# A change to a kernel

A Trainium2 kernel in raw Bass. Each change is traced through the code before it is run; then its result is given, and at the end why.

## The inputs

The reference program's inputs, by name, type and shape:

~~~text
x: float32 [8, 256, 128]
ctx_1024: float32 [8, 256, 128]
g_xattn: float32 [2]
g_ffn: float32 [2]
L0_xattn_Wq: float32 [128, 128]
L0_xattn_bq: float32 [128]
L0_xattn_Wk: float32 [128, 128]
L0_xattn_bk: float32 [128]
L0_xattn_Wv: float32 [128, 128]
L0_xattn_bv: float32 [128]
L0_xattn_Wo: float32 [128, 128]
L0_xattn_bo: float32 [128]
L0_ffn_integration_weight: float32 [128]
L0_ffn_mu: float32 [128]
L0_ffn_router_w1: float32 [128, 32]
L0_ffn_router_b1: float32 [32]
L0_ffn_router_w2: float32 [32, 8]
L0_ffn_router_b2: float32 [8]
L0_ffn_halt_w1: float32 [128, 32]
L0_ffn_halt_b1: float32 [32]
L0_ffn_halt_w2: float32 [32, 1]
L0_ffn_halt_b2: float32 [1]
L0_ffn_expert_w1: float32 [8, 256, 64]
L0_ffn_expert_b1: float32 [8, 64]
L0_ffn_expert_w2: float32 [8, 64, 384]
L0_ffn_expert_b2: float32 [8, 384]
L0_ffn_shared_w1: float32 [256, 64]
L0_ffn_shared_b1: float32 [64]
L0_ffn_shared_w2: float32 [64, 384]
L0_ffn_shared_b2: float32 [384]
L0_ffn_shared_weight: float32 []
L0_ffn_refine_w1: float32 [128, 256]
L0_ffn_refine_b1: float32 [256]
L0_ffn_refine_w2: float32 [256, 128]
L0_ffn_refine_b2: float32 [128]
L1_ffn_Wr: float32 [128, 8]
L1_ffn_br: float32 [8]
L1_ffn_W1: float32 [8, 128, 512]
L1_ffn_b1: float32 [8, 512]
L1_ffn_W2: float32 [8, 128, 512]
L1_ffn_b2: float32 [8, 512]
L1_ffn_W3: float32 [8, 512, 128]
L1_ffn_b3: float32 [8, 128]
~~~

## The kernel

This version passes the check below. Parts that the changes do not touch are left out, as marked.

~~~python
from contextlib import ExitStack
import concourse.bass as bass
from concourse import mybir
F32 = mybir.dt.float32
F32R = mybir.dt.float32r
BF16 = mybir.dt.bfloat16
U32 = mybir.dt.uint32
U16 = mybir.dt.uint16
I32 = mybir.dt.int32
F8 = mybir.dt.float8e4
ALU = mybir.AluOpType
ACT = mybir.ActivationFunctionType
AX = mybir.AxisListType
B, S, D = 8, 256, 128
T = B * S
P = 128
NT = T // P
CH = 512
NC = T // CH
TC = CH // P
BC = CH // S
H, HD = 16, 8
PAIRS = H // 2
GROUPS = H // 4
PAIR_AFTER = (0, 2, 4, 6, 8, 10, 12, 14)
MAXIMA_AFTER = (1, 9)
LEAD = PAIRS + 4
ROWS = 6 * HD
EPS = 1e-5
E = 8
HID = 64
DT = 0.1
FF = 512
MT = FF // P
ONE_BF16 = 0x3F80
CAP = 40.0
REGION = T
BLOCKS = (2 * T + E * (P - 1)) // P
SLOTS = (E - 1) * REGION + BLOCKS * P
ROW = D + 2
WCOLS = 2 * FF + MT * D + 2 * MT
B1_AT, B2_AT, W3_AT = 2 * FF, 2 * FF + MT, 2 * FF + 2 * MT
W_BUFS, X_BUFS = 4, 8
AHEAD = 3
GR = 2 * TC
class Chain:
    def __init__(self, engine, semaphore):
        self.engine, self.semaphore, self.n = engine, semaphore, 0
    def then(self, instruction):
        instruction.then_inc(self.semaphore, 1)
        self.n += 1
    def wait(self):
        self.engine.wait_ge(self.semaphore, self.n)
def flamingo(nc, a, out):
    ctx = ExitStack()
    with ctx:
        def sb(name, shape, dt=F32):
            return ctx.enter_context(nc.sbuf_tensor(name, shape, dt))
        def sem(name):
            return ctx.enter_context(nc.semaphore(name))
        x = sb("x", [P, NT, D])
        xn = sb("xn", [P, NT, D])
        xT = sb("xT", [P, T])
        ident = sb("ident", [P, P])
        identb = sb("identb", [P, P], BF16)
        stats = sb("stats", [P, NT, 6])
        meanvar = sb("meanvar", [P, NT, 2])
        rstd = sb("rstd", [P, NT])
        minus_half = sb("minus_half", [P, NT])
        gates = sb("gates", [P, 4])
        tg = sb("tg", [P, 4])
        rw1 = sb("rw1", [P, 32])
        rw2 = sb("rw2", [32, E])
        rb1 = sb("rb1", [32, 1])
        rb2 = sb("rb2", [P, E])
        ew1 = sb("ew1", [P, 2, E * HID])
        eb1 = sb("eb1", [P, 4])
        ew2 = sb("ew2", [P, 4, 3 * D])
        eb2 = sb("eb2", [P, 3 * D])
        choice_rows = sb("choice_rows", [P, 6])
        eb2_parts = sb("eb2_parts", [P, 2, 3 * D], BF16)
        eb2_rows = sb("eb2_rows", [P, 2, 3 * D], BF16)
# ... lines 83 to 97 left out
        def sa(name, shape, dt=F32):
            return stage_a.enter_context(nc.sbuf_tensor(name, shape, dt))
# ... lines 100 to 108 left out
        rest = sa("rest", [P, 2, CH])
        parts = sa("parts", [P, NC, 2, 3, CH], BF16)
        qs = sa("qs", [P, PAIRS, T], BF16)
        ks = sa("ks", [P, PAIRS, T], BF16)
        v_all = xT[:].rearrange("p (t h d) -> p t h d", h=H, d=HD)
        v_aug = sa("v_aug", [P, BC, 2, H, 32])
        probs = sa("probs", [P, 2, 4, 2, S])
        negmax = sa("negmax", [P, PAIRS, 2, 2])
        max_parts = sa("max_parts", [P, 2, 2, 2, 2, 4], BF16)
        maxT = sa("maxT", [16, 2, S], BF16)
        sumsT = sa("sumsT", [P, CH // 32, 32])
        recip = sa("recip", [P, CH // 32, 2])
# ... lines 121 to 124 left out
        def sm(name, shape, dt=F32):
            return stage_b.enter_context(nc.sbuf_tensor(name, shape, dt))
# ... lines 127 to 154 left out
        def sc(name, shape, dt=F32):
            return stage_c.enter_context(nc.sbuf_tensor(name, shape, dt))
# ... lines 157 to 168 left out
        before, ones = route_b[:, 0:P], route_b[:, P:2 * P]
# ... lines 170 to 208 left out
        stacked = nc.dram_tensor("stacked", [2, D, 6, T], BF16).ap()
        sorted_x = nc.dram_tensor("sorted_x", [SLOTS, ROW], F32).ap()
        sorted_y = nc.dram_tensor("sorted_y", [2 * T + SLOTS, D], F32).ap()
        psum = ctx.enter_context(nc.psum_tensor("psum", [P, 8, CH], F32))
        bank = [psum[:, i, :] for i in range(8)]
# ... lines 214 to 217 left out
        for b in range(B):
            for h in range(H):
                slots.append(("head", b, h))
                if h in MAXIMA_AFTER and b + 1 < B:
                    slots.append(("max", b + 1, MAXIMA_AFTER.index(h)))
        slot_of = {what: n for n, what in enumerate(slots)}
# ... lines 224 to 237 left out
        v_ready = sem("v_ready")
        parts_ready = sem("parts_ready")
        stacked_out = [sem(f"stacked_out{c}") for c in range(NC)]
        stacks_in = [sem(f"stacks_in{c}") for c in range(NC)]
        key_ones = sem("key_ones")
        v_aug_ready = sem("v_aug_ready")
        s1_ready = sem("s1_ready")
        max_done = sem("max_done")
        max_parts_ready = sem("max_parts_ready")
        max_rows_in = [sem(f"max_rows_in{half}") for half in range(2)]
# ... lines 248 to 251 left out
        y_psum = sem("y_psum")
        x1_ready = sem("x1_ready")
        dve_step = sem("dve_step")
        pool_step = sem("pool_step")
# ... lines 256 to 332 left out
        N_CONSTS = 9
        N_WEIGHTS = 23
        N_SMALL2 = 8
        block = ctx.enter_context(nc.Block())
        def chunk(c):
            return slice(c * CH, (c + 1) * CH)
        ROUTE_AT = (5, 7)
        RANK_AT = NT * E
        TOTAL_AT = RANK_AT + NC * GR * E
        READS = tuple((step, c) for c in range(NC) for step in ("choose", "slots"))
        def gate_use(it, c):
            return (4 + 3 * it) * c + 4 * NC * it
        @block.sync
        def _(sp):
            xv = a["x"].rearrange("(t p) f -> p t f", p=P)
            sp.dma_start(x[:, 0:TC, :], xv[:, 0:TC, :]).then_inc(x_in[0], 16)
            for dst, src in ((ident, a["ident"]), (wqT, a["wqT"]), (wkT, a["wkT"]), (wvT, a["wvT"])):
                sp.dma_start(dst[:], src).then_inc(consts_in, 16)
            sp.dma_start(ctxT[:], a["ctxT"]).then_inc(ctx_in, 16)
            for c in range(1, NC):
                sp.dma_start(x[:, c * TC:(c + 1) * TC, :], xv[:, c * TC:(c + 1) * TC, :]).then_inc(x_in[c], 16)
            for dst, src in ((rw1, "rw1"), (rw2, "rw2"), (rb1, "rb1"), (ew1, "ew1"), (eb1, "eb1"), (ew2, "ew2"), (eb2, "eb2"),
                             (choice_rows, "choice_rows"), (sw1, "sw1"), (sb1, "sb1"), (sw2, "sw2"), (sb2, "sb2"), (hw2, "hw2"),
                             (mu, "mu"), (iota24, "iota24"), (fw1, "fw1"), (fb1, "fb1"), (fw2, "fw2")):
                sp.dma_start(dst[:], a[src]).then_inc(weights_in, 16)
            for dst, src in ((rb2, "rb2"), (hb2, "hb2"), (iw, "iw"), (fb2, "fb2")):
                sp.dma_start(dst[:], a[src].partition_broadcast(P)).then_inc(weights_in, 16)
            sp.dma_start(shared_w[:, 0:1], a["shared_w"].partition_broadcast(P)).then_inc(weights_in, 16)
            for h in range(2):
                sp.dma_start(ks[64 * h + ROWS:64 * h + ROWS + 2, :, :].bitcast(U16), a["key_ones"].rearrange("r (p n) -> r p n", p=PAIRS)).then_inc(key_ones, 16)
            def stack_out(c):
                sp.wait_ge(parts_ready, c + 1)
                pc = parts[:, c]
                for s, r0, r1, lo in ((0, 0, 3, 0), (0, 3, 4, 2), (0, 4, 6, 1)):
                    sp.dma_start(stacked[s, :, r0:r1, chunk(c)], pc[:, s, lo:lo + r1 - r0, :]).then_inc(stacked_out[c], 16)
                for r0, r1, part in ((0, 3, 2), (3, 5, 1), (5, 6, 0)):
                    sp.dma_start(stacked[1, :, r0:r1, chunk(c)],
                                 pc[:, 1, part:part + 1, :].to_broadcast([P, r1 - r0, CH])).then_inc(stacked_out[c], 16)
            def stack_in(c):
                sp.wait_ge(stacked_out[c], 96)
                for h in range(2):
                    rows = slice(64 * h, 64 * h + ROWS)
                    view = stacked.rearrange("s (p a d) r n -> s a (d r) p n", a=2, d=HD)
                    sp.dma_start(qs[rows, :, chunk(c)], view[0, h, :, :, chunk(c)]).then_inc(stacks_in[c], 16)
                    sp.dma_start(ks[rows, :, chunk(c)], view[1, h, :, :, chunk(c)]).then_inc(stacks_in[c], 16)
            def place_maxima(b, half):
                sp.wait_ge(exp_done, slot_of["max", b, half] + 1)
                for h in range(2):
                    for r in range(2):
                        row = 64 * h + ROWS + r
                        sp.dma_start(qs[row:row + 1, 4 * half:4 * half + 4, b * S:(b + 1) * S],
                                     maxT[8 * h + 4 * r:8 * h + 4 * r + 4, half, :]).then_inc(max_rows_in[half], 16)
# ... lines 385 to 398 left out
            for b in range(3, B):
                place_maxima(b, 0)
                place_maxima(b, 1)
            sp.wait_ge(x1_ready, B)
            sp.dma_start(choice_sel.bitcast(U16), a["choice_sel"]).then_inc(selectors_in, 16)
            sp.dma_start(weight_sel, a["weight_sel"]).then_inc(selectors_in, 16)
# ... lines 405 to 409 left out
            for c in range(NC):
                sp.dma_start(ctxm[:, c * TC:(c + 1) * TC, :], cv[:, c * TC:(c + 1) * TC, :]).then_inc(ctx2_in, 16)
            for dst, src in ((wr[:], a["wr"]), (br[:], a["br"].partition_broadcast(P)), (b3[:], a["b3"]), (iota8[:], a["iota8"]),
                             (route_f[:], a["route_f"]), (route_b[:].bitcast(U16), a["route_b"]), (seen[:, 0, :].bitcast(U16), a["seen0"]),
                             (xp[:, :, :, D:D + 1].rearrange("p t k o -> p (t k) o").bitcast(U32), a["home"])):
                sp.dma_start(dst, src, allow_slow_non_contiguous=True).then_inc(small2_in, 16)
            sp.wait_ge(table_ready, 1)
            def load_weights(j):
                expert = sp.value_load(table[0:1, j, 0:1], min_val=0, max_val=E - 1)
                w = a["wall"][bass.ds(expert, 1)].rearrange("o p n -> (o p) n")
                if j >= W_BUFS:
                    sp.wait_ge(gated_ready, MT * (j - W_BUFS + 1))
                sp.dma_start(wb[:, j % W_BUFS, 0:W3_AT], w[:, 0:W3_AT]).then_inc(w_in[j % W_BUFS], 16)
                if j >= W_BUFS:
                    sp.wait_ge(down_psum, j - W_BUFS + 1)
                sp.dma_start(wb[:, j % W_BUFS, W3_AT:], w[:, W3_AT:]).then_inc(w3_in[j % W_BUFS], 16)
            def load_rows(j):
                start = sp.value_load(table[0:1, j, 1:2], min_val=0, max_val=SLOTS - P)
                if j >= X_BUFS:
                    sp.wait_ge(yb_out[j % X_BUFS], 16 * (j // X_BUFS))
                sp.dma_start(xb[:, j % X_BUFS, :], sorted_x[bass.ds(start, P), :]).then_inc(xb_in[j % X_BUFS], 16)
# ... lines 431 to 453 left out
        def _(pool):
            steps = Chain(pool, pool_step)
            steps.then(nc.gpsimd.memset(minus_half[:], -0.5))
            def rstd_of_chunk(norm, c):
                pool.wait_ge(stats_ready, NC * norm + c + 1)
                r = rstd[:, c * TC:(c + 1) * TC]
                steps.then(nc.gpsimd.tensor_scalar(r, meanvar[:, c * TC:(c + 1) * TC, 1], EPS, None, ALU.add))
                steps.wait()
                nc.gpsimd.tensor_tensor(r, r, minus_half[:, 0:TC], ALU.pow).then_inc(rstd_ready, 1)
            def rstd_of(norm):
                for c in range(NC):
                    rstd_of_chunk(norm, c)
            def rstd_of_first():
                for c in range(NC):
                    rstd_of_chunk(0, c)
# ... lines 469 to 475 left out
            def add_output_bias():
                pool.wait_ge(bo_gated, 1)
                pool.wait_ge(parts_ready, NC)
                for c in range(NC):
                    pool.wait_ge(xn_ready, c + 1)
                    xc = x[:, c * TC:(c + 1) * TC, :]
                    nc.gpsimd.tensor_tensor(xc, xc, bo[:].rearrange("p (o f) -> p o f", o=1).to_broadcast([P, TC, D]), ALU.add).then_inc(xb_ready, 1)
# ... lines 483 to 504 left out
            for b in range(B):
# ... lines 506 to 509 left out
                for s in range(2):
                    dst = v_aug[:, b % BC].rearrange("p k (g a j) c -> p (k g) a j c", a=2, j=4)
                    src = v_all[:, 2 * b:2 * b + 2].rearrange("p t (g a j) d -> p (t g) a j d", a=2, j=4)
                    nc.gpsimd.tensor_copy(dst[:, :, s, :, 16 * s:16 * s + HD], src[:, :, s]).then_inc(v_aug_ready, 1)
                if b == 1:
                    add_output_bias()
                    scale_weights()
                if b > BC and b % BC == 0:
                    rstd_of_chunk(1, b // BC - 2)
            rstd_of_chunk(1, NC - 2)
# ... lines 520 to 537 left out
            def send_rows(c, groups):
                pool.wait_ge(slots_ready, c + 1)
                pool.wait_ge(weighed, c + 1)
                pool.wait_ge(second_rows, c + 1)
                pool.wait_ge(xn_ready, 3 * NC + c + 1)
                pool.wait_ge(small2_in, 16 * N_SMALL2)
                pool.wait_ge(slots_cleared, 16)
                for g in groups:
                    t, k = c * TC + g // 2, g % 2
                    nc.gpsimd.indirect_dma_start(sorted_x, bass.IndirectOffsetOnAxis(ap=slot[:, 2 * t + k:2 * t + k + 1], axis=0),
                                                 xp[:, t, k, :], None).then_inc(rows_out[c], 16)
# ... lines 549 to 561 left out
        def _(act):
            for dst, src in ((qk_bias, a["qk_bias"]), (gates, a["gates"]), (bv, a["bv"].partition_broadcast(P)),
                             (bo, a["bo"].partition_broadcast(P)), (wo, a["wo"])):
                act.dma_start(dst[:], src).then_inc(consts_in, 16)
            act.wait_ge(consts_in, 16 * N_CONSTS)
            nc.scalar.activation(tg[:], gates[:], ACT.Tanh).then_inc(tg_ready, 1)
            for c in range(NC):
# ... lines 569 to 571 left out
                for s in range(2):
# ... lines 573 to 575 left out
                    nc.scalar.activation(qk[:, s, :], ps[:], ACT.Identity, bias=qk_bias[:, s:s + 1]).then_inc(qk_high, 1)
                    nc.scalar.activation(parts[:, c, s, 2, :], ps[:], ACT.Identity, bias=qk_bias[:, s:s + 1]).then_inc(qk_high, 1)
            for n, (what, b, h) in enumerate(slots):
                act.wait_ge(s2_ready, n + 1)
# ... lines 580 to 583 left out
                else:
                    g = GROUPS * b + h // 4
                    if h % 4 == 0 and g >= 2:
                        act.wait_ge(pv_done, g - 1)
                    nc.scalar.activation(probs[:, g % 2, h % 4, :, :], s2[n % 2].rearrange("p (k q) -> p k q", k=2), ACT.Exp,
                                         scale=float(HD) ** -0.5).then_inc(exp_done, 1)
            act.wait_ge(weights_in, 16 * N_WEIGHTS)
            for c in range(NC):
                act.wait_ge(xT_psum, NC + c + 1)
                nc.scalar.copy(xT[:, chunk(c)], bank[c][:]).then_inc(xT_ready, 1)
            act.wait_ge(x1_ready, B)
            for c in range(NC):
                act.wait_ge(router_psum, c + 1)
# ... lines 597 to 603 left out
            for n in range(0, 8 * NC, 2):
                k, j, c = n % 8 // 4, n % 4, n // 8
                act.wait_ge(chosen_psum, n + 1)
                nc.scalar.activation(chosen[:, k, j, c, :], bank[4 + n % 4][:], ACT.Copy, saturate=False).then_inc(chosen_ready, 1)
            for n in range(2 * NC):
                act.wait_ge(weight_psum, n + 1)
                nc.scalar.copy(weight[:, n % 2, n // 2, :], bank[n % 4][:]).then_inc(weight_ready, 1)
            steps = Chain(act, act_step)
            def gelus(it, c):
                n = NC * it + c
                for j in range(4):
                    e = 4 * n + j
                    act.wait_ge(hidden_psum, 5 * n + j + 1)
                    if e >= 2:
                        act.wait_ge(masked_first, e - 1)
                        act.wait_ge(masked_second, e - 1)
                    nc.scalar.activation(unmasked[:, e % 2, :], bank[(5 * n + j) % 2][:], ACT.Gelu, bias=eb1[:, j:j + 1]).then_inc(gelu_done, 1)
                act.wait_ge(hidden_psum, 5 * n + 5)
                nc.scalar.activation(shared_h[:, c, :], bank[(5 * n + 4) % 2][0:96, :], ACT.Gelu, bias=sb1[:, 0:1]).then_inc(gelu_done, 1)
            def softplus(it, c):
                for k in range(3):
                    u = 3 * (NC * it + c) + k
                    act.wait_ge(capped_ready, u + 1)
                    t = soft[:, k, c % 2, :]
                    steps.then(nc.scalar.activation(t, t, ACT.Exp))
                    steps.wait()
                    nc.scalar.activation(t, t, ACT.Ln, bias=1.0).then_inc(ln_done, 1)
            def sigmoids(it, c):
                n = NC * it + c
                if n:
                    act.wait_ge(state_ready, n)
                outs = [(halt, hb2[:, 0:1])] + [(sig_g[:, k, :], sb2[:, 2:3] if k == 0 else 0.0) for k in range(3)]
                if it:
                    outs += [(sig_a[:, k, :], sb2[:, 0:1] if k == 0 else 0.0) for k in range(3)]
                for i, (dst, bias) in enumerate(outs):
                    w = gate_use(it, c) + i
                    act.wait_ge(gate_psum, w + 1)
                    nc.scalar.activation(dst[:] if i == 0 else dst, bank[5 + w % 3][:], ACT.Sigmoid, bias=bias).then_inc(sigmoid_done, 1)
            for it in range(2):
                for c in range(NC):
# ... lines 644 to 648 left out
            for c in range(NC):
                for m in range(2):
                    act.wait_ge(refine_psum, 2 * c + m + 1)
                    if c >= 1 and m == 0:
                        act.wait_ge(refined_psum, c)
                    nc.scalar.activation(w2t[:, m, :], bank[m][:], ACT.Gelu, bias=fb1[:, m:m + 1]).then_inc(refine_h_ready, 1)
# ... lines 655 to 657 left out
            def copy_xT3(c):
                act.wait_ge(xT_psum, 3 * NC + c + 1)
                nc.scalar.copy(xT[:, chunk(c)], bank[6][:]).then_inc(xT_ready, 1)
                tc = slice(c * TC, (c + 1) * TC)
                nc.scalar.copy(xp[:, tc, 1, 0:D], xp[:, tc, 0, 0:D]).then_inc(second_rows, 1)
            def second_weights(c):
                act.wait_ge(gap2_ready, c + 1)
                tc = slice(c * TC, (c + 1) * TC)
                nc.scalar.activation(w_top[:, tc, 1], gap2[:, tc], ACT.Exp).then_inc(w2nd_ready, 1)
# ... lines 667 to 690 left out
            def copy_rowsT(j):
                act.wait_ge(xbT_psum, j + 1)
                if j >= 2:
                    act.wait_ge(up2_psum, j - 1)
                nc.scalar.copy(xbT[:, j % 2, :], bank[6 + j % 2][:, 0:P]).then_inc(xbT_ready, 1)
# ... lines 696 to 707 left out
        def _(dve):
            steps = Chain(dve, dve_step)
            def layer_norm_stats(c):
                for t in range(c * TC, (c + 1) * TC):
                    steps.then(nc.vector.bn_stats(stats[:, t, :], x[:, t, :]))
                steps.wait()
                for t in range(c * TC, (c + 1) * TC):
                    last = nc.vector.bn_aggr(meanvar[:, t, :], stats[:, t, :])
                last.then_inc(stats_ready, 1)
            def layer_norm_apply(c, n):
                dve.wait_ge(rstd_ready, n)
                for t in range(c * TC, (c + 1) * TC):
                    last = nc.vector.tensor_scalar(xn[:, t, :], x[:, t, :], meanvar[:, t, 0:1], rstd[:, t:t + 1],
                                                   ALU.subtract, ALU.mult)
                last.then_inc(xn_ready, 1)
            def layer_norm_rows(c):
                dve.wait_ge(rstd_ready, 3 * NC + c + 1)
                for t in range(c * TC, (c + 1) * TC):
                    last = nc.vector.tensor_scalar(xp[:, t, 0, 0:D], x[:, t, :], meanvar[:, t, 0:1], rstd[:, t:t + 1],
                                                   ALU.subtract, ALU.mult)
                last.then_inc(xn_ready, 1)
# ... lines 729 to 735 left out
            dve.wait_ge(consts_in, 16 * N_CONSTS)
            steps.then(nc.vector.tensor_copy(identb[:], ident[:]))
            dve.wait_ge(tg_ready, 1)
            nc.vector.tensor_scalar(bo[:], bo[:], tg[:, 0:1], None, ALU.mult).then_inc(bo_gated, 1)
            for c in range(NC):
# ... lines 741 to 744 left out
                for s in range(2):
                    pc = parts[:, c, s]
                    dve.wait_ge(qk_high, 4 * c + 2 * s + 2)
                    nc.vector.tensor_tensor(rest[:, s, :], qk[:, s, :], pc[:, 2, :], ALU.subtract).then_inc(qk_used, 1)
# ... lines 749 to 752 left out
                    if s == 0:
                        steps.then(last)
                last.then_inc(parts_ready, 1)
            def maxima(b, p):
                n = PAIRS * b + p
                dve.wait_ge(s1_ready, n + 1)
                i = s1[n % 2][0]
                nc.vector.tensor_reduce(negmax[:, p].rearrange("p h q -> p (h q)"), psum[:, i:i + 2, :].rearrange("p h (q k) -> p (h q) k", q=2),
                                        AX.X, ALU.max, negate=True).then_inc(max_done, 1)
            def split_maxima(b, half):
                dve.wait_ge(max_done, PAIRS * b + 4 * half + 4)
                if b:
                    dve.wait_ge(s2_ready, slot_of["max", b - 1, half] + 1)
                high, low = (max_parts[:, half, :, :, r, :] for r in range(2))
                exact = negmax[:, 4 * half:4 * half + 4].rearrange("p c h q -> p q h c")
                steps.then(nc.vector.tensor_copy(high, exact))
                steps.wait()
                nc.vector.tensor_tensor(low, exact, high, ALU.subtract).then_inc(max_parts_ready, 1)
# ... lines 771 to 783 left out
            def residual(b):
                dve.wait_ge(y_psum, b + 1)
                if b % BC == 0:
                    dve.wait_ge(xb_ready, b // BC + 1)
                xb = x[:, 2 * b:2 * b + 2, :].rearrange("p t f -> p (t f)")
                nc.vector.scalar_tensor_tensor(xb, o[b % 2][:, 0:2 * D], tg[:, 0:1], xb, ALU.mult, ALU.add).then_inc(x1_ready, 1)
            def maxima_of(n):
                if n < B * PAIRS:
                    b, p = n // PAIRS, n % PAIRS
                    maxima(b, p)
                    if p % 4 == 3:
                        split_maxima(b, p // 4)
            for n in range(LEAD):
                maxima_of(n)
            for b in range(B):
                for p in range(PAIRS):
                    if p == 2 and b > 0:
                        normalise(b - 1)
                    if p == 5 and b > 0:
                        residual(b - 1)
                    if b > 1 and b % BC == 1:
                        if p == 3:
                            dve.wait_ge(x1_ready, b - 1)
                            layer_norm_stats(b // BC - 1)
                        if p == 6:
                            layer_norm_apply(b // BC - 1, NC + b // BC)
                    maxima_of(PAIRS * b + LEAD + p)
            normalise(B - 1)
            residual(B - 1)
            dve.wait_ge(x1_ready, B)
            layer_norm_stats(NC - 1)
            layer_norm_apply(NC - 1, 2 * NC)
# ... lines 816 to 848 left out
            for n in range(1, 8 * NC, 2):
                k, j, c = n % 8 // 4, n % 4, n // 8
                dve.wait_ge(chosen_psum, n + 1)
                nc.vector.tensor_copy(chosen[:, k, j, c, :], bank[4 + n % 4][:], saturate=False).then_inc(routeT32_ready, 1)
            dve.wait_ge(chosen_ready, 4 * NC)
            dve.wait_ge(weight_psum, 2 * NC)
            def mask_first(it, c):
                for j in range(4):
                    e = 4 * (NC * it + c) + j
                    dve.wait_ge(gelu_done, 5 * (NC * it + c) + j + 1)
                    nc.vector.tensor_tensor(hidden[:, 0, j, c, :], unmasked[:, e % 2, :], chosen[:, 0, j, c, :], ALU.mult).then_inc(masked_first, 1)
            def softplus(it, c):
                def capped(k):
                    u = 3 * (NC * it + c) + k
                    dve.wait_ge(soft_psum, u + 1)
                    nc.vector.tensor_scalar(soft[:, k, c % 2, :], bank[2 + u % 3][:], sb2[:, 1:2] if k == 0 else 0.0, CAP,
                                            ALU.add, ALU.min).then_inc(capped_ready, 1)
                def uncapped(k):
                    u = 3 * (NC * it + c) + k
                    dve.wait_ge(ln_done, u + 1)
                    t = soft[:, k, c % 2, :]
                    nc.vector.scalar_tensor_tensor(t, bank[2 + u % 3][:], sb2[:, 1:2] if k == 0 else 0.0, t, ALU.add, ALU.max).then_inc(soft_done, 1)
# ... lines 871 to 876 left out
            def scale_first(c):
                s = [soft[:, k, c % 2, :] for k in range(3)]
                dve.wait_ge(soft_done, 3 * c + 3)
                steps.then(nc.vector.tensor_scalar(s[0], s[0], shared_w[:, 2:3], None, ALU.mult))
                steps.then(nc.vector.tensor_tensor(s[1], s[1], weight[:, 0, c, :], ALU.mult))
                steps.then(nc.vector.tensor_tensor(s[2], s[2], weight[:, 1, c, :], ALU.mult))
# ... lines 883 to 906 left out
            def scale_second(c):
                dve.wait_ge(soft_done, 3 * (NC + c) + 3)
                for k in range(3):
                    sk = soft[:, k, c % 2, :]
                    steps.then(nc.vector.scalar_tensor_tensor(sk, xT[:, chunk(c)], mu[:, 0:1], sk, ALU.subtract, ALU.mult))
# ... lines 912 to 955 left out
            def fuse(b):
                dve.wait_ge(exp2_done, b + 1)
                steps.then(nc.vector.reciprocal(sums2[:, b, :], sums2[:, b, :]))
                steps.wait()
                steps.then(nc.vector.tensor_scalar(sums2[:, b, :], sums2[:, b, :], tg[:, 1:2], None, ALU.mult))
                steps.wait()
                dve.wait_ge(fused_psum, b + 1)
                for q in range(2):
                    xt = x[:, 2 * b + q, :]
                    last = nc.vector.scalar_tensor_tensor(xt, bank[4 + b % 2][:, q * D:(q + 1) * D], sums2[:, b, q:q + 1], xt, ALU.mult, ALU.add)
                last.then_inc(x3_ready, 1)
# ... lines 967 to 990 left out
            def weights_of(c):
                tc = slice(c * TC, (c + 1) * TC)
                first, second, exps = xp[:, tc, 0, D + 1], xp[:, tc, 1, D + 1], w_top[:, tc, 1]
                dve.wait_ge(w2nd_ready, c + 1)
                steps.then(nc.vector.tensor_scalar(gap2[:, tc], exps, 1.0, None, ALU.add))
                steps.wait()
                steps.then(nc.vector.reciprocal(gap2[:, tc], gap2[:, tc]))
                steps.wait()
                nc.vector.tensor_scalar(first, gap2[:, tc], tg[:, 3:4], None, ALU.mult)
                nc.vector.scalar_tensor_tensor(second, gap2[:, tc], tg[:, 3:4], exps, ALU.mult, ALU.mult).then_inc(weighed, 1)
            def slots_of(c):
                dve.wait_ge(rank_psum, c + 1)
                ranks = bank[7][:, RANK_AT + c * GR * E:RANK_AT + (c + 1) * GR * E].rearrange("p (g e) -> p g e", e=E)
                nc.vector.tensor_tensor(place[:], ranks, is_top[:, c * TC:(c + 1) * TC, :, :].rearrange("p t k e -> p (t k) e"),
                                        ALU.mult).then_inc(counts_read, 1)
                dve.wait_ge(counts_read, READS.index(("slots", c)) + 1)
                steps.then(nc.vector.tensor_reduce(slot_f[:, c * GR:(c + 1) * GR], place[:], AX.X, ALU.add))
                steps.wait()
                nc.vector.tensor_copy(slot[:, c * GR:(c + 1) * GR], slot_f[:, c * GR:(c + 1) * GR]).then_inc(slots_ready, 1)
            for b in range(B + 2):
                if b < B:
                    dve.wait_ge(scores_psum, b + 1)
                    nc.vector.tensor_reduce(negmax2[:, b, :], bank[b % 2][:].rearrange("p (q k) -> p q k", q=2), AX.X, ALU.max,
                                            negate=True).then_inc(negmax2_ready, 1)
                if b > 1:
                    fuse(b - 2)
                    if b % BC == 1:
                        dve.wait_ge(x3_ready, b - 1)
                        layer_norm_stats(b // BC - 1)
                    if b % BC == 0 and b > BC:
                        layer_norm_rows(b // BC - 2)
                if b in (5, 7, 9):
# ... lines 1023 to 1063 left out
            def keep_result(j):
                dve.wait_ge(down_psum, j + 1)
                if j >= X_BUFS:
                    dve.wait_ge(yb_out[j % X_BUFS], 16 * (j // X_BUFS))
                nc.vector.tensor_scalar(yb[:, j % X_BUFS, :], bank[4 + j % 2][:, 0:D], xb[:, j % X_BUFS, D + 1:ROW], None, ALU.mult).then_inc(yb_ready, 1)
# ... lines 1069 to 1088 left out
        def _(pe):
            pe.wait_ge(consts_in, 16 * N_CONSTS)
            for c in range(NC):
# ... lines 1092 to 1095 left out
                    pe.wait_ge(v_ready, c - 1)
                for t in range(TC):
                    last = nc.tensor.transpose(bk[0][:, t * P:(t + 1) * P], xn[:, c * TC + t, :], ident[:])
                last.then_inc(xT_psum, 1)
                if c == 0:
                    pe.wait_ge(ctx_in, 16)
                nc.tensor.matmul(bk[2][:], wkT[:], ctxT[:, chunk(c)], start=True, stop=True)
                for t in range(TC):
                    n = (c * TC + t) * P
                    nc.tensor.matmul(bk[3][:, t * D:(t + 1) * D], ctxT[:, n:n + P], wvT[:], start=True, stop=True)
                pe.wait_ge(xT_ready, c + 1)
                nc.tensor.matmul(bk[1][:], wqT[:], xT[:, chunk(c)], start=True, stop=True).then_inc(qkv_psum, 1)
            def scores_by_query(b, p):
                n = PAIRS * b + p
                if n >= 2:
                    pe.wait_ge(max_done, n - 1)
                for q in range(2):
                    for h in range(2):
                        last = nc.tensor.matmul(bank[s1[n % 2][h]][:, q * S:(q + 1) * S],
                                                qs[64 * h:64 * h + ROWS, p, b * S + q * P:b * S + (q + 1) * P],
                                                ks[64 * h:64 * h + ROWS, p, b * S:(b + 1) * S], start=True, stop=True)
                last.then_inc(s1_ready, 1)
            def transpose_maxima(b, half):
                n = slot_of["max", b, half]
                pe.wait_ge(max_parts_ready, 2 * b + half + 1)
                if n >= 2:
                    pe.wait_ge(exp_done, n - 1)
                for q in range(2):
                    last = nc.tensor.transpose(s2[n % 2].bitcast(BF16)[0:16, q * P:(q + 1) * P],
                                               max_parts[:, half, q].rearrange("p h r c -> p (h r c)"), identb[:])
                last.then_inc(s2_ready, 1)
            def scores_by_key(b, h):
                n = slot_of["head", b, h]
                if h % 8 == 0:
                    pe.wait_ge(max_rows_in[h // 8], 64 * (b + 1))
                if n >= 2:
                    pe.wait_ge(exp_done, n - 1)
                rows = slice(64 * (h % 2), 64 * (h % 2) + ROWS + 2)
                for k in range(2):
                    last = nc.tensor.matmul(s2[n % 2][:, k * S:(k + 1) * S],
                                            ks[rows, h // 2, b * S + k * P:b * S + (k + 1) * P],
                                            qs[rows, h // 2, b * S:(b + 1) * S], start=True, stop=True)
                last.then_inc(s2_ready, 1)
            def weigh_values(b, g):
                pe.wait_ge(exp_done, slot_of["head", b, 4 * g + 3] + 1)
                if g == 0:
                    pe.wait_ge(v_aug_ready, 2 * b + 2)
                    if b >= 2:
                        pe.wait_ge(x1_ready, b - 1)
                for k in range(2):
                    for j in range(4):
                        last = nc.tensor.matmul(o[b % 2][32 * j:32 * j + 32, (g // 2) * S:(g // 2 + 1) * S],
                                                v_aug[:, b % BC, k, 4 * g + j, :], probs[:, g % 2, j, k, :],
                                                start=(g % 2 == 0 and k == 0), stop=(g % 2 == 1 and k == 1), skip_group_check=True)
                last.then_inc(pv_done, 1)
            def project(b):
                pe.wait_ge(attn_ready, b + 1)
                for q in range(2):
                    for half in range(2):
                        last = nc.tensor.matmul(o[b % 2][:, q * D:(q + 1) * D], attnT[:, b % 2, half, q * P:(q + 1) * P], wo[:, half, :],
                                                start=(half == 0), stop=(half == 1))
                last.then_inc(y_psum, 1)
            pe.wait_ge(qk_high, 4 * NC)
            pe.wait_ge(v_ready, NC)
            pe.wait_ge(stacks_in[0], 64)
            for n in range(LEAD):
                scores_by_query(n // PAIRS, n % PAIRS)
                if n in (5, 9):
                    transpose_maxima(0, n // 8)
            pe.wait_ge(key_ones, 32)
            for b in range(B):
                for h in range(H):
                    scores_by_key(b, h)
                    if h in MAXIMA_AFTER and b + 1 < B:
                        transpose_maxima(b + 1, MAXIMA_AFTER.index(h))
                    if h == 1 and b:
                        weigh_values(b - 1, GROUPS - 1)
                    if h in PAIR_AFTER:
                        n = PAIRS * b + LEAD + PAIR_AFTER.index(h)
                        if n < B * PAIRS:
                            if n % (BC * PAIRS) == 0:
                                pe.wait_ge(stacks_in[n // (BC * PAIRS)], 64)
                            scores_by_query(n // PAIRS, n % PAIRS)
                    if h % 4 == 1 and h > 4:
                        weigh_values(b, h // 4 - 1)
                    if h == 8 and b > 0:
                        project(b - 1)
            weigh_values(B - 1, GROUPS - 1)
            def transpose_chunk(c, norm, first):
                pe.wait_ge(xn_ready, NC * norm + c + 1)
                for t in range(TC):
                    last = nc.tensor.transpose(bank[first + c][:, t * P:(t + 1) * P], xn[:, c * TC + t, :], ident[:])
                last.then_inc(xT_psum, 1)
            pe.wait_ge(max_done, PAIRS * B)
            for c in range(NC - 1):
                transpose_chunk(c, 1, 0)
            project(B - 1)
            pe.wait_ge(weights_in, 16 * N_WEIGHTS)
            pe.wait_ge(x1_ready, B)
            transpose_chunk(NC - 1, 1, 0)
            for c in range(NC):
                pe.wait_ge(xT_ready, NC + c + 1)
                if c >= 2:
                    pe.wait_ge(router_h_ready, c - 1)
                nc.tensor.matmul(bank[4 + c % 2][0:32, :], rw1[:], xT[:, chunk(c)], start=True, stop=True).then_inc(router_psum, 1)
            for c in range(NC):
                pe.wait_ge(router_h_ready, c + 1)
                for t in range(TC):
                    n = c * TC + t
                    last = nc.tensor.matmul(bank[6][:, n * E:(n + 1) * E], router_h[:, c, t * P:(t + 1) * P], rw2[:], start=True, stop=True)
            last.then_inc(logits_psum, 1)
            pe.wait_ge(route_ready, 1)
            pe.wait_ge(selectors_in, 32)
            for c in range(NC):
                for t in range(TC):
                    last = nc.tensor.transpose(bank[c][:, t * P:(t + 1) * P], route[:, c * TC + t, :], ident[:])
                last.then_inc(routeT_psum, 1)
            for n in range(8 * NC):
                k, j, c = n % 8 // 4, n % 4, n // 8
                pe.wait_ge(routeT_ready, c + 1)
                if n >= 4 and n % 2 == 0:
                    pe.wait_ge(chosen_ready, n // 2 - 1)
                if n >= 4 and n % 2 == 1:
                    pe.wait_ge(routeT32_ready, NC + n // 2 - 1)
                nc.tensor.matmul(bank[4 + n % 4][:], choice_sel[:, k, j, :], routeT[:, c, :], start=True, stop=True).then_inc(chosen_psum, 1)
            pe.wait_ge(routeT_ready, NC)
            pe.wait_ge(routeT32_ready, NC)
            for n in range(2 * NC):
                if n >= 4:
                    pe.wait_ge(weight_ready, n - 3)
                nc.tensor.matmul(bank[n % 4][:], weight_sel[:, n % 2, :], routeT32[:, n // 2, :], start=True, stop=True).then_inc(weight_psum, 1)
            pe.wait_ge(weight_ready, 2 * NC)
            pe.wait_ge(chosen_ready, 4 * NC)
            pe.wait_ge(routeT32_ready, NC + 4 * NC)
            pe.wait_ge(eb2_ready, 1)
            def hidden_units(it, c):
                n = NC * it + c
                if it:
                    pe.wait_ge(state_ready, c + 1)
                for j in range(5):
# ... lines 1236 to 1238 left out
                    if j < 4:
                        w, dst = ew1[:, :, j * P:(j + 1) * P], bank[m % 2][:]
                    else:
                        w, dst = sw1, bank[m % 2][0:96, :]
                    last = nc.tensor.matmul(dst, w[:, 0, :], xT[:, chunk(c)], start=True, stop=not it)
                    if it:
                        last = nc.tensor.matmul(dst, w[:, 1, :], v[:, c, :], start=False, stop=True)
                    last.then_inc(hidden_psum, 1)
            def controller(dst, k, part, c):
                cols = slice(part * D, (part + 1) * D)
                if k == 0:
                    return nc.tensor.matmul(dst, sw2[:, cols], shared_h[:, c, :], start=True, stop=True)
                nc.tensor.matmul(dst, eb2_rows[:, k - 1, cols], routeT[:, c, :], start=True, stop=False)
                for j in range(4):
                    last = nc.tensor.matmul(dst, ew2[:, j, cols], hidden[:, k - 1, j, c, :], start=False, stop=(j == 3))
                return last
            def soft_parts(it, c):
                n = NC * it + c
                pe.wait_ge(gelu_done, 5 * n + 5)
                pe.wait_ge(masked_first, 4 * n + 4)
                pe.wait_ge(masked_second, 4 * n + 4)
                for k in range(3):
                    u = 3 * n + k
                    if u >= 3:
                        pe.wait_ge(soft_done, u - 2)
                    controller(bank[2 + u % 3][:], k, 1, c).then_inc(soft_psum, 1)
            def gate_parts(it, c):
                for i in range(7 if it else 4):
                    w = gate_use(it, c) + i
                    if w >= 3:
                        pe.wait_ge(sigmoid_done, w - 2)
                    dst = bank[5 + w % 3][:]
                    if i == 0:
                        last = nc.tensor.matmul(dst, hw2[:], shared_h[:, c, :], start=True, stop=True)
                    else:
                        last = controller(dst, (i - 1) % 3, 2 if i < 4 else 0, c)
                    last.then_inc(gate_psum, 1)
            for it in range(2):
# ... lines 1277 to 1282 left out
            for c in range(NC):
# ... lines 1284 to 1286 left out
                for m in range(2):
                    if c:
                        pe.wait_ge(refine_h_ready, 2 * (c - 1) + m + 1)
                    nc.tensor.matmul(bank[m][:], fw1[:, m * P:(m + 1) * P], xT[:, chunk(c)], start=True, stop=True).then_inc(refine_psum, 1)
                pe.wait_ge(refine_h_ready, 2 * c + 2)
                if c >= 2:
# ... lines 1293 to 1306 left out
            def rows_to_columns(c):
                pe.wait_ge(xn_ready, 3 * NC + c + 1)
                if c:
                    pe.wait_ge(xT_ready, 3 * NC + c)
                for t in range(TC):
                    last = nc.tensor.transpose(bank[6][:, t * P:(t + 1) * P], xp[:, c * TC + t, 0, 0:D], ident[:])
                last.then_inc(xT_psum, 1)
            def route_logits(c):
                if c == 0:
                    pe.wait_ge(small2_in, 16 * N_SMALL2)
                pe.wait_ge(xT_ready, 3 * NC + c + 1)
                if c:
                    pe.wait_ge(counts_read, READS.index(("choose", c)))
                for t in range(TC):
                    n = c * TC + t
                    last = nc.tensor.matmul(bank[7][:, n * E:(n + 1) * E], xT[:, n * P:(n + 1) * P], wr[:], start=True, stop=True)
                last.then_inc(logits2_psum, 1)
            def route_ranks(c):
# ... lines 1325 to 1329 left out
                tops = is_top[:, c * TC:(c + 1) * TC, :, :].rearrange("p t k e -> p (t k) e")
                dst = bank[7][:, at:at + GR * E].rearrange("p (g e) -> p g e", e=E)
                nc.tensor.matmul(dst, before, tops, start=True, stop=False)
                nc.tensor.matmul(dst, ones, seen[:, c:c + 1, :].to_broadcast([P, GR, E]), start=False, stop=False)
                for g in range(GR - 1):
                    last = nc.tensor.matmul(dst[:, g + 1:GR, :], ones, tops[:, g:g + 1, :].to_broadcast([P, GR - 1 - g, E]),
                                            start=False, stop=(g == GR - 2))
                last.then_inc(rank_psum, 1)
            for b in range(B + 2):
                if b in (5, 7, 9):
                    rows_to_columns((b - 5) // 2)
                if b < B:
                    if b >= 2:
                        pe.wait_ge(exp2_done, b - 1)
                    for q in range(2):
                        last = nc.tensor.matmul(bank[b % 2][:, q * S:(q + 1) * S], xT[:, (2 * b + q) * P:(2 * b + q + 1) * P],
                                                ctxT2[:, b * S:(b + 1) * S], start=True, stop=True)
                    last.then_inc(scores_psum, 1)
                if 0 < b <= B:
# ... lines 1349 to 1376 left out
            pe.wait_ge(counts_read, len(READS))
            nc.tensor.matmul(bank[7][:, TOTAL_AT:TOTAL_AT + E], ones, seen[:, NC, :], start=True, stop=True).then_inc(total_psum, 1)
            pe.wait_ge(x3_ready, B)
            pe.wait_ge(share_ready, 1)
# ... lines 1381 to 1386 left out
            for c in range(NC):
# ... lines 1388 to 1390 left out
                for t in range(TC):
                    last = nc.tensor.matmul(bank[6 + c % 2][:, t * D:(t + 1) * D], shareT[:, c, t * P:(t + 1) * P], b3[:], start=True, stop=True)
                last.then_inc(bias3_psum, 1)
            pe.wait_ge(shareT_ready, NC)
            def rows_T(j):
                pe.wait_ge(xb_in[j % X_BUFS], 16 * (j // X_BUFS + 1))
                if j >= 2:
                    pe.wait_ge(xbT_ready, j - 1)
                else:
                    pe.wait_ge(bias3_added, NC - 1 + j)
                nc.tensor.transpose(bank[6 + j % 2][:, 0:P], xb[:, j % X_BUFS, 0:D], ident[:]).then_inc(xbT_psum, 1)
            def up(j):
                w = wb[:, j % W_BUFS, :]
                pe.wait_ge(w_in[j % W_BUFS], 16 * (j // W_BUFS + 1))
                pe.wait_ge(xbT_ready, j + 1)
                if j >= 2:
                    pe.wait_ge(gated_ready, MT * (j - 1))
                for i, psum in enumerate((up1_psum, up2_psum)):
                    for m in range(MT):
                        last = nc.tensor.matmul(bank[2 * i + j % 2][:, m * P:(m + 1) * P], w[:, i * FF + m * P:i * FF + (m + 1) * P],
                                                xbT[:, j % 2, :], start=True, stop=True)
                    last.then_inc(psum, 1)
            def down(j):
                w = wb[:, j % W_BUFS, W3_AT:W3_AT + MT * D]
                pe.wait_ge(w3_in[j % W_BUFS], 16 * (j // W_BUFS + 1))
                pe.wait_ge(gated_ready, MT * (j + 1))
                if j >= 2:
                    pe.wait_ge(yb_ready, j - 1)
                for m in range(MT):
                    last = nc.tensor.matmul(bank[4 + j % 2][:, 0:D], gated[:, j % 2, m, :], w[:, m * D:(m + 1) * D],
                                            start=(m == 0), stop=(m == MT - 1))
                last.then_inc(down_psum, 1)
# ... lines 1423 to 1431 left out
def lay_out(i, np):
# ... lines 1433 to 1466 left out
    return {
# ... lines 1468 to 1473 left out
        "shared_w": f["shared_weight"].reshape(1), "iota24": np.broadcast_to(np.tile(np.arange(E, dtype=np.float32), 3), (P, 24)),
# ... lines 1475 to 1483 left out
        "wqT": i["L0_xattn_Wq"].T, "wkT": i["L0_xattn_Wk"].T, "wvT": i["L0_xattn_Wv"].T,
        "wo": wo.reshape(P, 2, D), "key_ones": np.full((2, PAIRS * T), ONE_BF16, np.uint16),
        "qk_bias": np.stack([i["L0_xattn_bq"], i["L0_xattn_bk"]], 1),
        "bv": i["L0_xattn_bv"], "bo": i["L0_xattn_bo"],
        "gates": np.broadcast_to(np.concatenate([i["g_xattn"], i["g_ffn"]]), (P, 4)),
    }
_OUTS = [((8, 256, 128), 'float32')]
def kernel(**inputs):
# ... lines 1492 to 1497 left out
    arrays = lay_out(i, _np)
    nc = _bacc.Bacc("TRN2", target_bir_lowering=False, num_devices=1)
    a = {}
    feed = {}
    for name, v in arrays.items():
        v = c(v)
        feed[f"in_{name}_dram"] = v
        a[name] = nc.dram_tensor(f"in_{name}_dram", v.shape, _mybir.dt.from_np(v.dtype), kind="ExternalInput").ap()
    out = nc.dram_tensor("out_0_dram", (T, D), F32, kind="ExternalOutput").ap()
# ... lines 1507 to 1510 left out
~~~

## The check

Each version is built for the chip and then run in the instruction-level simulator with its race detector on. The run must end, and the outputs must be finite and agree with the reference within bounds. A version can fail by a data race, a semaphore race, a deadlock, NaN or inf, wrong values, a read of memory that it has not written, or a refusal by the build. The simulator fills memory that was never written with NaN and refuses most reads of bytes that still belong to an earlier tile. The race detector takes semaphore waits and drains, with what follows from them, as order. Queue order serves between TensorE's matmuls and transposes, except in the row-tile case below; on another engine it does not order a compute instruction's write after an earlier compute instruction's read, whatever the distance. It also counts as data races, when nothing orders them, two engines on one PSUM bank and 32-partition quadrant, reads included; two matmuls from different row tiles of one tiling mode into one bank and quadrant; and two Pool instructions in which different Q7 cores both read or both write the same 16 partitions, the cores being counted from each operand's start partition. A wait on an engine's compute instruction covers its earlier compute instructions. Most reads of SBUF or PSUM bytes last written under another tensor's name are refused, padding included.

## Change 1, to the kernel above

~~~diff
--- before.py
+++ after.py
@@ -24,6 +24,7 @@
 GROUPS = H // 4
 PAIR_AFTER = (0, 2, 4, 6, 8, 10, 12, 14)
 MAXIMA_AFTER = (1, 9)
+FILL = {0: 3, 2: 1, 4: 1, 6: 1, 8: 4, 10: 3, 12: 2}
 LEAD = PAIRS + 4
 ROWS = 6 * HD
 EPS = 1e-5
@@ -1148,6 +1149,9 @@
                                                 v_aug[:, b % BC, k, 4 * g + j, :], probs[:, g % 2, j, k, :],
                                                 start=(g % 2 == 0 and k == 0), stop=(g % 2 == 1 and k == 1), skip_group_check=True)
                 last.then_inc(pv_done, 1)
+            def keep_busy(dst, times):
+                for _ in range(times):
+                    nc.tensor.matmul(dst, identb[:], parts[:, 0, 0, 0, 0:S], start=True, stop=True, skip_group_check=True)
             def project(b):
                 pe.wait_ge(attn_ready, b + 1)
                 for q in range(2):
@@ -1158,7 +1162,9 @@
             pe.wait_ge(qk_high, 4 * NC)
             pe.wait_ge(v_ready, NC)
             pe.wait_ge(stacks_in[0], 64)
+            pe.wait_ge(parts_ready, 1)
             for n in range(LEAD):
+                keep_busy(o[0][:, S:2 * S], 2)
                 scores_by_query(n // PAIRS, n % PAIRS)
                 if n in (5, 9):
                     transpose_maxima(0, n // 8)
@@ -1175,7 +1181,17 @@
                         if n < B * PAIRS:
                             if n % (BC * PAIRS) == 0:
                                 pe.wait_ge(stacks_in[n // (BC * PAIRS)], 64)
+                            if b and h in FILL:
+                                if h == 0 and b >= 2:
+                                    pe.wait_ge(x1_ready, b - 1)
+                                keep_busy(o[b % 2][:, S:2 * S], FILL[h])
                             scores_by_query(n // PAIRS, n % PAIRS)
+                    if b == B - 2 and 8 <= h <= 12:
+                        keep_busy(o[b % 2][:, S:2 * S], 1)
+                    if b == B - 1:
+                        if h == 0:
+                            pe.wait_ge(max_done, PAIRS * B)
+                        keep_busy(bank[0][:, 0:S], 1)
                     if h % 4 == 1 and h > 4:
                         weigh_values(b, h // 4 - 1)
                     if h == 8 and b > 0:
~~~

### Trace

1. The diff, in order.
 - `FILL` maps h to a count: 0:3, 2:1, 4:1, 6:1, 8:4, 10:3, 12:2.
 - `keep_busy(dst, times)` adds matmuls of `identb` by `parts[:, 0, 0, 0, 0:S]` into `dst`, each `start=True, stop=True, skip_group_check=True`, with no increment.
 - The lead-in gains `pe.wait_ge(parts_ready, 1)` and two fillers per trip into `o[0][:, S:2 * S]`.
 - In the head loop, for b > 0 and n < 64, fillers go to `o[b % 2][:, S:2 * S]`. At h = 0, b >= 2, there is a wait on `x1_ready`.
 - For b = 6 and h from 8 to 12, one filler goes to `o[0]`. For b = 7 each h puts one into `bank[0][:, 0:S]`, after a wait `max_done >= 64` at h = 0.

2. Operands. The stationary operand is `identb` [128, 128] bf16, the moving one is 256 bf16 columns, and the output is 128 partitions by 256 fp32 in PSUM. This is legal and within one bank. `parts` chunk 0 ends with `last.then_inc(parts_ready, 1)` on DVE, and `identb` was copied earlier on DVE. A wait on that increment covers both. The split lines that fill part 0 are partly left out, but `stack_out` reads all of `parts[:, c]` after the same semaphore value, so the bytes are complete. `parts` shows no later write in this stage.

3. Do the new waits hang? Take b = 2, h = 0: `x1_ready >= 1` needs `residual(0)`. DVE reaches it at b' = 1, p = 5, after `maxima_of` up to n = 8 + 12 + 4 = 24. PE issued n = 20 to 27 during b = 1, and `project(0)` at b = 1, h = 8. `residual(0)` also needs `xb_ready >= 1`, given by Pool at its b = 1. All of it precedes PE's b = 2. A middle trip, b = 4: `x1_ready >= 3` needs `residual(2)` at DVE b' = 3, p = 5, after n = 40. PE issued that at b = 3, h = 8. No cycle appears in the printed lines.

4. `max_done >= 64` at b = 7, h = 0: the last query scores are n = 48 + 12 + 3 = 63, at b = 6, h = 6. DVE reaches `maxima_of(63)` at b' = 6, p = 3, after `normalise(5)`, whose products PE finished by b = 6, h = 1. It is satisfiable.

5. Bank conflicts. The definition of `o`, `s1` and `s2` is left out. For bank 0, `transpose_chunk(c, 1, 0)` already writes banks 0 to 2 right after the same `max_done` wait, before `project(B - 1)` writes `o[1]`; the value 64 ends the last DVE read of the query scores. For `o[b % 2]`, the previous reader is batch b-2, whose last read is `residual(b - 2)`. `x1_ready >= b - 1` covers it, at h = 0, before any filler of the batch. For b = 1, `o[1]` has no earlier attention batch, and the lead-in waits cover `qk_high` and `v_ready`. Batch b-1's readers use the other `o`. These accesses are ordered as far as printed.

6. Does a filler damage data of its own batch? In bytes, the filler covers columns 256 to 511. `weigh_values` puts g = 0 and 1 in columns 0 to 255, g = 2 and 3 in columns 256 to 511. Fillers for g = 2, 3: h = 12 is before `weigh_values(b, 2)` at h = 13, whose `start` overwrites. In b = 1 to 5 nothing goes to `o[b % 2]` between h = 13 and h = 1 of the next batch; b = 6 stops at h = 12. So the upper half keeps its sums.

7. The lower half, by written bits. `start=(g % 2 == 0 and k == 0)` and `stop=(g % 2 == 1 and k == 1)` keep one group open from g = 0 to g = 1. The calls sit at `if h % 4 == 1 and h > 4`: g = 0 at h = 5, g = 1 at h = 9. For b = 1 the PE order is:
 - h = 5: g = 0, k = 0 with `start`, four quadrants, columns 0 to 255; then k = 1 adds.
 - h = 6: index 3 of `PAIR_AFTER`, n = 8 + 12 + 3 = 23 < 64, so one filler with `start=True` into `o[1][:, 256:512]`, all 128 partitions.
 - h = 8: n = 24, four fillers more.
 - h = 9: g = 1, k = 0 with `start=False`.

8. "PSUM — Partial Sum Buffer" of the Trainium skill states that a matmul opening a group clears the written bits, not the data, of the whole 2 KiB bank over every quadrant it writes, whatever columns it covers. `o[1]` is addressed by columns 0 to 511 fp32, which is 2048 bytes; a matmul output of `weigh_values` or `project` lies within one bank, and the two halves share `o[b % 2]`. The filler at h = 6 therefore clears the bits of columns 0 to 255 in all four quadrants. At h = 9 the matmul without `start` finds clear bits and overwrites. The g = 0 product is lost; k = 1 of g = 1 adds onto g = 1 alone.

9. Does a flag close this? `skip_group_check=True` only silences the group check; it changes no bits. PE queue order does not help, since it is exactly the order listed. The same happens for b = 2 to 5, and for b = 6 (h = 6 has n = 63, and h = 8 and 9 add fillers). Batch 0 has no filler in its loop, batch 7 none into `o`.

10. What value results? Pool writes `dst[:, :, s, :, 16 * s:16 * s + HD]`: heads of even g use columns 0 to 7 of each 32, heads of odd g columns 16 to 23. Since g = 0 and g = 1 accumulate into the same 32 rows, their values and their softmax sums must sit in separate columns, with zeros in the other group's columns. `recip` has two entries per 32-block, one per half. After the overwrite, the rows of g = 0, its sum row included, hold only g = 1's zero columns times `probs`: exactly 0.

11. `normalise` is partly left out, so the exact reciprocal line is not seen. `sumsT` and `recip` nevertheless indicate a reciprocal of those sums. A sum of 0 gives inf, and 0 times inf gives NaN, in `attnT` of batch 1. `project(1)` would spread it over all features of `x`. Were the zero guarded in the unseen line, the loss of heads 0 to 3 would still give wrong finite values.

12. Weighing: no race or hang was found, and the operands are legal. The fault is certain on every schedule: fillers at h = 6 and h = 8 open a new group in a bank whose g = 0/1 accumulation is open. The first visible sign should be inf from the reciprocal of a zero softmax sum in batch 1, with finite wrong values as the second possibility.

Verdict before the run: it produces NaN or inf (chance of passing: 6 in 100).

### Result

The version produced NaN or inf.

~~~text
NonfiniteError: recip has 16384 nonfinite elements, 25%
~~~

## Trying a fix

Steps 7 to 10 found this fault. `recip` is nonfinite because the fillers at h = 6 and 8 clear the bits under the open g = 0/1 sums, leaving zero sums for g = 0. The 25% fits one group of `GROUPS = 4`.

~~~diff
--- before.py
+++ after.py
@@ -1150,7 +1150,7 @@
                                                 start=(g % 2 == 0 and k == 0), stop=(g % 2 == 1 and k == 1), skip_group_check=True)
                 last.then_inc(pv_done, 1)
-            def keep_busy(dst, times):
+            def keep_busy(dst, times, start=True):
                 for _ in range(times):
-                    nc.tensor.matmul(dst, identb[:], parts[:, 0, 0, 0, 0:S], start=True, stop=True, skip_group_check=True)
+                    nc.tensor.matmul(dst, identb[:], parts[:, 0, 0, 0, 0:S], start=start, stop=True, skip_group_check=True)
             def project(b):
                 pe.wait_ge(attn_ready, b + 1)
@@ -1185,8 +1185,8 @@
                                 if h == 0 and b >= 2:
                                     pe.wait_ge(x1_ready, b - 1)
-                                keep_busy(o[b % 2][:, S:2 * S], FILL[h])
+                                keep_busy(o[b % 2][:, S:2 * S], FILL[h], start=not 5 < h < 10)
                             scores_by_query(n // PAIRS, n % PAIRS)
                     if b == B - 2 and 8 <= h <= 12:
-                        keep_busy(o[b % 2][:, S:2 * S], 1)
+                        keep_busy(o[b % 2][:, S:2 * S], 1, start=not 5 < h < 10)
                     if b == B - 1:
                         if h == 0:
~~~

From h = 6 to h = 9 the fillers no longer clear bits, so g = 1 adds onto g = 0. The `start` of g = 0 at h = 5 cleared the upper half's bits: the first filler there overwrites, later ones add finite values, and the `start` at h = 13 discards them. Counts, waits and columns stay. The remaining risks are the left-out placement of `o` and a bank conflict that the NaN hid; neither looks likely. Chance of passing: 88 in 100.

The patched version passed the check.

The run confirms the cause and the patch, which was not run on a chip. It cures the fault: g = 1 again adds onto g = 0, with no order added and no filler, count or destination given up. The condition also covers the filler at b = 6, h = 9, which the cause does not name. The values that the fillers from h = 6 to h = 9 leave in the upper half are overwritten already by the first filler at h = 10, which has `start=True`; the `start` at h = 13 discards what the fillers from h = 10 to h = 12 leave. No run tested the `FILL[h]` hunk and the b = 6 hunk apart. No other printed place needs mending.

## Why change 1 failed

The deciding rule is the one that step 8 takes from the skill page on PSUM: `start=True` clears written bits by bank and quadrant, not by the columns written. Before the change nothing came between g = 0 at h = 5 and g = 1 at h = 9 in that bank, since `project(b - 1)` at h = 8 goes to the other `o`. A chip would be harmed too: the page measured this clearing, with no error raised (not run here).

The trace in hindsight. The forecast before the run was right, and steps 7 and 8 decided it. The result settles the doubt of step 11, which rested on the partly left-out `normalise`: a nonfinite `recip` shows that the zero sums were not guarded. Step 5 rested on the left-out definitions of `o`, `s1` and `s2`; the patched version, which keeps the same destinations and waits, shows no conflict. No second fault showed.

To carry over. When filler matmuls are added to a PSUM bank, list every accumulation group open there between its first and last matmul; on trn2 a filler with `start=True` clears the written bits of the whole bank in the quadrants it writes, even if its columns are disjoint.
